# A change to a kernel

A Trainium2 kernel in raw Bass. Each change is traced through the code before it is run; then its result is given, and at the end why.

## The inputs

The reference program's inputs, by name, type and shape:

~~~text
L0_attn_x: float32 [8, 512, 128]
L0_attn_ln_g: float32 [128]
L0_attn_ln_b: float32 [128]
L0_attn_w_xproj: float32 [128, 192]
L0_attn_w_dt: float32 [64, 128]
L0_attn_b_dt: float32 [128]
L0_attn_A_log: float32 [128, 64]
L0_attn_D_ssm: float32 [128]
L0_attn_w_ssm_out: float32 [128, 128]
L0_attn_wq: float32 [128, 128]
L0_attn_wk: float32 [128, 32]
L0_attn_wv: float32 [128, 32]
L0_attn_wo: float32 [128, 128]
L0_attn_rel_bias: float32 [65, 16]
L0_attn_w_wm: float32 [128, 128]
L0_attn_b_wm: float32 [128]
L0_attn_episodic: float32 [1, 512, 16]
L0_attn_w_dc1: float32 [16, 64]
L0_attn_b_dc1: float32 [64]
L0_attn_w_dc2: float32 [64, 128]
L0_attn_b_dc2: float32 [128]
L0_attn_w_imp: float32 [128, 1]
L0_attn_b_imp: float32 [1]
L0_attn_w_conv: float32 [128, 4]
L0_attn_b_conv: float32 [128]
L0_ffn_kernel: float32 [128, 128]
L0_ffn_bias: float32 [128]
L0_ffn_a: float32 [128, 16]
L0_ffn_b: float32 [16, 128]
~~~

## The kernel

This version passes the check below. Parts that the changes do not touch are left out, as marked.

~~~python
from contextlib import ExitStack
import concourse.bass as bass
from concourse import mybir
F32 = mybir.dt.float32
BF16 = mybir.dt.bfloat16
ALU = mybir.AluOpType
ACT = mybir.ActivationFunctionType
AX = mybir.AxisListType
NB = 8
L = 512
D = 128
NT = L // 128
H, KVH, HD = 16, 4, 8
REP = H // KVH
W = 32
NBLK = L // W
HALO = W
LP = L + 2 * HALO
NS = 64
DTR = 64
SE = 512
CD = 16
TAPS = 4
RANK = 16
EPS = 1e-5
MASKED = -1.0e9
BIG = 3.0e38
UNITS = D // 2
PAIRS = UNITS // 2
GROUPS = UNITS // 4
RW_ATTN, RW_SSM, RW_CONV, RW_MEM, MEM_MIX = 0.2, 0.45, 0.15, 0.2, 0.3
ROUND = 12582912.0
RELPAD = 160
PRE = {n: i for i, n in enumerate(["xaT", "xnT", "dti", "dtpre", "B", "C", "q", "k", "v"])}
MEM = {n: i for i, n in enumerate(["es0", "conv", "es1", "pt0", "es2", "pt1", "es3", "pt2", "pt3"])}
TAIL = {n: i for i, n in enumerate(["proj", "back", "zT", "ffn"])}
N_PRE, N_MEM, N_TAIL = len(PRE), len(MEM), len(TAIL)
JOB_AT = {12: ("t", "back"), 14: ("p", "xaT"), 15: ("p", "xnT"), 17: ("t", "zT"), 18: ("t", "ffn"),
          22: ("p", "dti"), 23: ("p", "dtpre"), 27: ("p", "B"), 29: ("p", "C"), 31: ("m", "es0"),
          37: ("m", "conv"), 39: ("m", "es1"), 41: ("m", "pt0"), 44: ("m", "es2"), 47: ("m", "pt1"),
          48: ("m", "es3"), 51: ("p", "q"), 52: ("m", "pt2"), 55: ("m", "pt3"), 56: ("p", "k"),
          62: ("p", "v")}
EMPTY_LAG = 0
N_EARLY = 6
JOB_SLOT = {name: s for s, (_, name) in JOB_AT.items()}
AT = {
    "reduce": 3, "y_copy": 2, "project": 0, "proj_copy": 11, "residual": 13, "aggr2": 15, "root2": 13,
    "normalise2": 16, "output": 20,
    "ln_stats": 0, "ln_aggr": 2, "ln_root": 4, "ln_apply": 11, "scale_xn": 12, "softplus_exp": 23, "sum": 26,
    "softplus_logs": 25, "rounding": 27, "log1p": 25, "dt": 25, "u": 28, "high": 35, "r0": 36, "r1": 37,
    "mid": 41, "lo0": 41, "lo1": 43,
    "y_start": 5, "tanh": 37, "gate": 39,
}
SETUP_AT = 5
M_MAX_LAG, M_EXP_LAG, M_NORM_LAG = 1, 1, 4
SCORES_AT = {33 * k // 10: k for k in range(NBLK)}
BIAS_LAG, EXP_LAG, INV_LAG, NORM_LAG, PT_LAG, PT_COPY_LAG, PV_LAG, AO_COPY_LAG = 2, (3, 4), 6, 5, 10, 10, 12, 12
AHEAD = 2
def block_at(s, lag):
    return SCORES_AT.get(s - lag)
def memory_tile_at(s, lag):
    fam, name = JOB_AT.get(s - lag, ("", ""))
    return int(name[2]) if name[:2] == "es" else None
LN = {n: i + 1 for i, n in enumerate(
    ["stats", "aggr", "ve", "r", "vr", "vrr", "ve2", "r2", "xa", "xn"])}
N_LN = len(LN)
SP = {n: i + 1 for i, n in enumerate(
    ["abs", "relu", "exp", "sum", "ln", "lost", "log1p", "dt", "u", "hi0", "hi1", "r0", "r1", "mid0",
     "mid1", "lo0", "lo1"])}
N_SP = len(SP)
CV = {n: i + 1 for i, n in enumerate(["v", "tanh", "cs"])}
N_CV = len(CV)
L2 = {n: i + 1 for i, n in enumerate(["x1", "stats", "aggr", "ve", "r", "z"])}
N_L2 = len(L2)
N_PARTS_DMA = 24
N_PROJ = 3 + 4 + REP
N_Q_DMA = KVH * REP
N_V_DMA = 12
def hybrid_block_kernel(nc, x, ln_g, ln_b, w_xproj, w_dt, b_dt, A_log, D_ssm, w_ssm_out, wq, wk, wv,
                        wo, rel_bias, w_wm, b_wm, episodic, w_dc1, b_dc1, w_dc2, b_dc2, w_conv,
                        b_conv, ffn_w, ffn_bias, ffn_a, ffn_b, rel_dram, out):
    ctx = ExitStack()
    with ctx:
        def sb(name, shape, dt=F32):
            return ctx.enter_context(nc.sbuf_tensor(name, shape, dt))
        def sem(name):
            return ctx.enter_context(nc.semaphore(name))
        bank = [ctx.enter_context(nc.psum_tensor(f"bank{i}", [128, 512], F32)) for i in range(8)]
        dtP, uP, yP, sP, ptP, jobP = bank[0:2], bank[2:4], bank[4], bank[5], bank[6], bank[7]
        ident = sb("ident", [128, 128])
        sel_bc = sb("sel_bc", [96, GROUPS, 2, NS], BF16)
        sel_red = sb("sel_red", [128, GROUPS, 32])
        mhalf = sb("mhalf", [128, NT])
        eps_t = sb("eps_t", [128, NT])
        w_dti = sb("w_dti", [D, DTR])
# ... lines 96 to 112 left out
        alog2 = sb("alog2", [D, 2, NS])
        A_rep = sb("A_rep", [128, UNITS])
        epi = sb("epi", [128, 4, CD])
        w_dc1_s = sb("w_dc1_s", [CD, 64])
# ... lines 117 to 122 left out
        wf = sb("wf", [D, D])
        wf_abs = sb("wf_abs", [D, D])
        wmax = sb("wmax", [D, 1])
        wmax1 = sb("wmax1", [1, 1])
        ones_row = sb("ones_row", [1, 128])
        wsc = sb("wsc", [128, 4])
        W2 = sb("W2", [D, D])
        fa = sb("fa", [D, RANK])
        faT = sb("faT", [RANK, D])
        fb = sb("fb", [RANK, D])
        bias_row = sb("bias_row", [1, D])
        x_sb = sb("x_sb", [128, NB, NT, D])
        st = sb("st", [128, NT, 6])
        mv = sb("mv", [128, NT, 2])
        ve = sb("ve", [128, NT])
        rr = sb("rr", [128, NT])
        vr = sb("vr", [128, NT])
        rr2 = sb("rr2", [128, NT])
        xa = sb("xa", [128, NT, D])
        xn = sb("xn", [128, NT, D])
        xaT = [sb(f"xaT{p}", [D, LP]) for p in range(2)]
        xnT = sb("xnT", [D, L])
        B2 = [sb(f"B2_{p}", [128, L]) for p in range(2)]
        C2 = [sb(f"C2_{p}", [128, L]) for p in range(2)]
        sp_e, sp_r = (t[:, :, :].rearrange("p t d -> p (t d)") for t in (xn, xa))
        sp_l = sb("sp_l", [D, L])
        sp_t = sb("sp_t", [D, L])
        uv = sb("uv", [D, L])
        kn = uv[0:KVH * HD, :]
        dti, dtv, res = sp_l[0:DTR, :], sp_t, (sp_e, sp_r)
        parts = [sb(f"parts{i}", [D, 3, L], BF16) for i in range(2)]
        spread = [[sb(f"spread{i}_{p}", [96, 4, L], BF16) for p in range(2)] for i in range(2)]
        qn = sb("qn", [H * HD, L])
        v_tok = sb("v_tok", [128, NT, KVH, 32])
        q4 = sb("q4", [128, NBLK, REP, W])
        k4 = sb("k4", [128, KVH, LP])
        vw = sb("vw", [3 * W, NBLK, KVH, 32])
        dA = sb("dA", [128, 4, L])
        dbx = sb("dbx", [128, 3, L])
        hst = sb("hst", [128, 4, L])
        prod = sb("prod", [128, 8, L])
        yT = sb("yT", [D, L])
        s_sb = sb("s_sb", [128, 2, KVH, 3 * W])
        nmax = sb("nmax", [128, 2, KVH])
        prob = sb("prob", [128, 4, KVH, 3 * W])
        psum_r = sb("psum_r", [128, 4, KVH])
        pinv = sb("pinv", [128, 4, KVH])
        probT = sb("probT", [3 * W, KVH, 128])
        ao4 = sb("ao4", [128, REP, L])
        mmx = sb("mmx", [128, NT])
        msum = sb("msum", [128, NT])
        minv = sb("minv", [128, NT])
        mprob = sb("mprob", [128, 2, SE])
        mprobT = sb("mprobT", [128, 4, L])
        epiT, hidT, decT = mprobT[0:CD, 0, :], mprobT[0:64, 1, :], mprobT[:, 2, :]
        cv_v = sb("cv_v", [D, L])
        cv_a = sb("cv_a", [D, L])
        cs = sb("cs", [D, L])
        fT = sb("fT", [D, L])
        x1 = sb("x1", [128, NT, D])
        outb = sb("outb", [128, NT, D])
        st2 = sb("st2", [128, NT, 6])
        mv2 = sb("mv2", [128, NT, 2])
        vz = sb("vz", [128, NT])
        rz = sb("rz", [128, NT])
        zT, z = fT, outb
        x_in = [sem(f"x_in{i}") for i in range(2)]
        w_first, w_in = sem("w_first"), sem("w_in")
        a_in = sem("a_in")
        rel_out, bias_in = sem("rel_out"), sem("bias_in")
        bias_done = sem("bias_done")
        pool_zeros = sem("pool_zeros")
        w_scaled = sem("w_scaled")
        const_ready = sem("const_ready")
        init = sem("init")
        dt_ready, u_ready = sem("dt_ready"), sem("u_ready")
        exp_done, dbx_done, scan_done = sem("exp_done"), sem("dbx_done"), sem("scan_done")
        prod_done, red_done, y_started, y_evac = sem("prod_done"), sem("red_done"), sem("y_started"), sem("y_evac")
        s_ready, s_max = sem("s_ready"), sem("s_max")
# ... lines 202 to 205 left out
        ln_step, sp_step, cv_step, l2_step = sem("ln_step"), sem("sp_step"), sem("cv_step"), sem("l2_step")
        parts_in, k_in, v_in = sem("parts_in"), sem("k_in"), sem("v_in")
        q0_in, q_in = sem("q0_in"), sem("q_in")
        m_max, m_exp, m_inv, m_norm = sem("m_max"), sem("m_exp"), sem("m_inv"), sem("m_norm")
        out_ready, out_done = sem("out_ready"), sem("out_done")
        COUNT = {"p": N_PRE, "m": N_MEM, "t": N_TAIL}
        INDEX = {"p": PRE, "m": MEM, "t": TAIL}
        def wait(eng, s, value):
            if isinstance(value, int) and value <= 0:
                return
            eng.wait_ge(s, value)
        def job_count(fam, B, name):
            return B * COUNT[fam] + INDEX[fam][name] + 1
        def column(v):
            return v.rearrange("(p a) -> p a", a=1)
        def job_bank(front, name):
            return bank[4 + PRE[name] % 4] if front else jobP
        def wait_job(eng, fam, B, name):
            wait(eng, ready[fam], job_count(fam, B, name))
# ... lines 225 to 232 left out
        def first(B):
            return isinstance(B, int) and B == 0
        def last(B):
            return isinstance(B, int) and B == NB - 1
        INIT = {n: i + 1 for i, n in enumerate(
# ... lines 238 to 241 left out
        N_FIRST_DMA, N_W_DMA = 13, 18
# ... lines 243 to 250 left out
        def wait_heads(eng, B):
            if first(B):
                eng.wait_ge(q0_in, 16 * N_Q_DMA)
            else:
                wait(eng, q_in, B * 16 * N_Q_DMA)
        def softplus_step(eng, B, name):
            steps = {"log1p": (sp_l, sp_l, sp_t, ALU.subtract),
                     "dt": (dtv, sp_l, sp_r, ALU.add),
                     "u": (uv, dtv, xnT, ALU.mult)}
            o, a, b, op = steps[name]
            wait(eng, sp_step, B * N_SP + SP[name] - 1)
# ... lines 262 to 274 left out
        def _(sp):
            def x_load(b):
                sp.dma_start(x_sb[:, b, :, :], x[b].rearrange("(t p) d -> p t d", p=128)) \
                    .then_inc(x_in[min(b, 1)], 16)
# ... lines 279 to 303 left out
            def body(B, p):
                if not first(B):
                    store(B - 1, 1 - p)
                if not last(B):
                    front(B + 1, 1 - p)
            def load_weights():
# ... lines 310 to 326 left out
            def front(B, p):
                wait(sp, u_ready, (B - 1) * UNITS)
                wait(sp, dt_ready, (B - 1) * UNITS)
                for part, made in enumerate(("hi", "mid", "lo")):
                    for i in range(2):
                        wait(sp, sp_step, B * N_SP + SP[f"{made}{i}"])
                        for c in range(4):
                            sp.dma_start(spread[i][p][32 * part:32 * part + 32, c, :],
                                         parts[i][32 * c:32 * c + 32, part, :]).then_inc(parts_in, 16)
                if not first(B):
                    spread_heads(sp, B)
                wait(sp, done["p"], job_count("p", B, "k"))
                for g in range(KVH):
                    sp.dma_start(k4[32 * g:32 * g + HD, g, HALO:HALO + L], kn[g * HD:(g + 1) * HD, :]) \
                        .then_inc(k_in, 16)
                if first(B):
                    load_weights()
                wait(sp, done["p"], job_count("p", B, "v"))
                for j in range(3):
                    for m in range(4):
                        blocks = [n for n in range(NBLK) if 0 <= n - 1 + j < NBLK and (n - 1 + j) % 4 == m]
                        t0 = (blocks[0] - 1 + j) // 4
                        sp.dma_start(vw[32 * j:32 * j + 32, blocks[0]:blocks[-1] + 1:4, :, :]
                                     .rearrange("p n g h -> p n (g h)"),
                                     v_tok[32 * m:32 * m + 32, t0:t0 + len(blocks), :, :]
                                     .rearrange("p t g h -> p t (g h)")).then_inc(v_in, 16)
            def store(B, p):
                wait(sp, out_ready, B + 1)
                dst = out[B] if isinstance(B, int) else out[bass.ds(B, 1)].rearrange("a l d -> (a l) d")
                sp.dma_start(dst.rearrange("(t p) d -> p t d", p=128), outb[:, :, :]).then_inc(out_done, 16)
# ... lines 357 to 359 left out
        def _(act):
            act.wait_ge(init, INIT["A_t"])
            for j in range(2):
                ins = nc.scalar.activation(A_rep[64 * j:64 * j + 64, :],
                                           jobP[64 * j:64 * j + 64, 0:D].rearrange("p (g j) -> p g j", j=2)[:, :, j],
                                           ACT.Exp)
            ins.then_inc(init, 1)
            act.wait_ge(init, INIT["A_e"])
            nc.scalar.activation(A_rep[:, :], A_rep[:, :], ACT.Copy, scale=-1.0).then_inc(init, 1)
            act.wait_ge(init, INIT["rel_t"])
            act.wait_ge(const_ready, 1)
            nc.scalar.activation(relpad[:, W:W + 2 * W + 1], jobP[0:H, 0:2 * W + 1], ACT.Copy,
                                 scale=-1.0).then_inc(init, 1)
            def setup_step(s):
                if s == 0:
                    act.wait_ge(w_in, 16 * N_W_DMA)
                    act.wait_ge(init, INIT["epi_t"])
                    nc.scalar.activation(epiT, jobP[0:CD, :], ACT.Copy).then_inc(init, 1)
                if s == 1:
                    act.wait_ge(init, INIT["hid"])
                    nc.scalar.activation(hidT, jobP[0:64, :], ACT.Gelu, bias=bdc1_col[:, :]).then_inc(init, 1)
                if s == 2:
                    act.wait_ge(init, INIT["dec"])
                    nc.scalar.activation(decT, jobP[:, :], ACT.Identity, bias=bdc2_col).then_inc(init, 1)
                    act.wait_ge(init, INIT["dec_c"])
                    nc.scalar.activation(decTs[:, :], decT, ACT.Copy, scale=float(D) ** -0.5).then_inc(init, 1)
                if s == 3:
                    act.wait_ge(init, INIT["dec_t"])
                    nc.scalar.activation(dec_m[:, :, :].rearrange("p c d -> p (c d)"), jobP[:, :], ACT.Copy,
                                         scale=RW_MEM * MEM_MIX).then_inc(init, 1)
                    nc.scalar.activation(wf_abs[:, :], wf[:, :], ACT.Abs).then_inc(init, 1)
                if s == 5:
                    act.wait_ge(init, INIT["w_bc"])
                    nc.scalar.activation(wsc[:, 0:1], jobP[:, 0:1], ACT.Copy).then_inc(init, 1)
                if s == 6:
                    act.wait_ge(init, INIT["fa_t"])
                    nc.scalar.activation(faT[:, :], jobP[0:RANK, 0:D], ACT.Copy).then_inc(init, 1)
            def scale_xn(B):
                wait(act, ln_step, B * N_LN + LN["xa"])
                for t in range(NT):
                    ins = nc.scalar.activation(xn[:, t, :], xa[:, t, :], ACT.Copy, scale=rr2[:, t:t + 1])
                ins.then_inc(ln_step, 1)
            def pre_job(name, B, p, front=False):
                job = job_bank(front, name)
                wait_job(act, "p", B, name)
                if name == "xaT":
                    ins = nc.scalar.activation(xaT[p][:, HALO:HALO + L], job[:, :], ACT.Copy)
                elif name == "xnT":
                    ins = nc.scalar.activation(xnT[:, :], job[:, :], ACT.Identity, bias=b_col, scale=g_col)
                elif name == "dti":
                    ins = nc.scalar.activation(dti[:, :], job[0:DTR, :], ACT.Copy)
                elif name in "BC":
                    ins = nc.scalar.activation((B2 if name == "B" else C2)[p][:, :], job[:, :], ACT.Copy)
                elif name == "dtpre":
                    nc.scalar.activation(sp_e[:, :], job[:, :], ACT.Abs, bias=bdt_col).then_inc(sp_step, 1)
                    nc.scalar.activation(sp_r[:, :], job[:, :], ACT.Relu, bias=bdt_col).then_inc(sp_step, 1)
                    act.wait_ge(sp_step, B * N_SP + SP["relu"])
                    act.sem_inc(done["p"], 1)
                    return
                elif name == "k":
                    ins = nc.scalar.activation(kn, job[0:KVH * HD, :], ACT.Copy)
                elif name == "v":
                    wait(act, v_in, B * 16 * N_V_DMA)
                    ins = nc.scalar.activation(v_tok[:, :, :, 0:HD].rearrange("p t g h -> p (t g) h"),
                                               job[:, 0:128].rearrange("p (a h) -> p a h", h=HD), ACT.Copy)
                else:
                    if not first(B):
                        wait_heads(act, B - 1)
                    ins = nc.scalar.activation(qn[:, :], job[:, :], ACT.Copy, scale=-float(HD) ** -0.5)
                ins.then_inc(done["p"], 1)
            def softplus_exp(B):
                wait(act, sp_step, B * N_SP + SP["relu"])
                nc.scalar.activation(sp_e[:, :], sp_e[:, :], ACT.Exp, scale=-1.0).then_inc(sp_step, 1)
            def softplus_logs(B):
                wait(act, sp_step, B * N_SP + SP["sum"])
                nc.scalar.activation(sp_l[:, :], sp_e[:, :], ACT.Ln, bias=1.0).then_inc(sp_step, 1)
            def high_parts(B):
                wait(act, parts_in, B * 16 * N_PARTS_DMA)
                wait(act, sp_step, B * N_SP + SP["u"])
                for i, v in enumerate((dtv, uv)):
                    nc.scalar.activation(parts[i][:, 0, :], v[:, :], ACT.Copy).then_inc(sp_step, 1)
            def mid_parts(B):
                wait(act, sp_step, B * N_SP + SP["r1"])
                for i in range(2):
                    nc.scalar.activation(parts[i][:, 1, :], res[i][:, :], ACT.Copy).then_inc(sp_step, 1)
            def front(B, p):
                scale_xn(B)
                for name in PRE:
                    if name == "B":
                        softplus_exp(B)
                        softplus_logs(B)
                    if name == "q":
                        high_parts(B)
                    if name == "k":
                        mid_parts(B)
                    pre_job(name, B, p, front=True)
                for s in range(AHEAD):
                    unit_exp(B, s)
            def unit_exp(B, s):
                i, q = divmod(s, 4)
                wait(act, dt_ready, B * UNITS + s + 1)
                wait(act, scan_done, B * UNITS + s - 3)
                g = GROUPS * q + i
                nc.scalar.activation(dA[:, s % 4, :], dtP[s % 2][:, :], ACT.Exp, scale=A_rep[:, g:g + 1]) \
                    .then_inc(exp_done, 1)
            def y_copy(B):
                wait(act, red_done, (B + 1) * GROUPS)
                nc.scalar.activation(yT[:, :], yP[:, :], ACT.Copy).then_inc(y_evac, 1)
            def probabilities(B, k, half):
                if half == 0:
                    wait(act, s_max, B * NBLK + k + 1)
                    wait(act, pt_ready, B * NBLK + k - 3)
                for g in (2 * half, 2 * half + 1):
                    ins = nc.scalar.activation(prob[:, k % 4, g, :], s_sb[:, k % 2, g, :], ACT.Exp,
                                               bias=nmax[:, k % 2, g:g + 1], scale=-1.0,
                                               accum_out=psum_r[:, k % 4, g:g + 1])
                if half == 1:
                    ins.then_inc(p_exp, 1)
            def probT_copy(B, k):
                wait(act, pt_ready, B * NBLK + k + 1)
                wait(act, pv_ready, B * NBLK + k)
                nc.scalar.activation(probT[:, :, :].rearrange("p g t -> p (g t)"), ptP[0:3 * W, :], ACT.Copy) \
                    .then_inc(pt_evac, 1)
            def ao_copy(B, k):
                wait(act, pv_ready, B * NBLK + k + 1)
                if k == 0:
                    wait(act, ready["t"], B * N_TAIL - N_TAIL + 1)
                nc.scalar.activation(ao4[:, :, k * W:(k + 1) * W],
                                     ptP[:, 0:128].rearrange("p (r q) -> p r q", r=REP), ACT.Copy).then_inc(ao_evac, 1)
            def mem_exp(B, t):
                wait(act, m_max, B * NT + t + 1)
                if t >= 2:
                    wait_job(act, "m", B, f"pt{t - 2}")
                ins = nc.scalar.activation(mprob[:, t % 2, :], jobP[:, :], ACT.Exp, bias=mmx[:, t:t + 1],
                                           accum_out=msum[:, t:t + 1])
                ins.then_inc(m_exp, 1)
                act.wait_ge(m_exp, B * NT + t + 1)
                act.sem_inc(done["m"], 1)
            def memT_copy(B, t):
                wait_job(act, "m", B, f"pt{t}")
                if t == 0:
                    wait(act, ready["t"], B * N_TAIL - N_TAIL + 1)
                nc.scalar.activation(mprobT[:, :, t * 128:(t + 1) * 128],
                                     jobP[:, :].rearrange("p (c t) -> p c t", c=4), ACT.Copy).then_inc(done["m"], 1)
            def conv_bias(B):
                wait_job(act, "m", B, "conv")
                nc.scalar.activation(cv_v[:, :], jobP[:, :], ACT.Identity, bias=bconv_col).then_inc(cv_step, 1)
                act.wait_ge(cv_step, B * N_CV + CV["v"])
                act.sem_inc(done["m"], 1)
            def conv_tanh(B):
                nc.scalar.activation(cv_a[:, :], cv_v[:, :], ACT.Tanh, scale=0.5).then_inc(cv_step, 1)
            def proj_copy(B):
                wait_job(act, "t", B, "proj")
                nc.scalar.activation(fT[:, :], jobP[:, :], ACT.Identity, bias=bwm_s[:, :]).then_inc(done["t"], 1)
            def zT_copy(B):
                wait_job(act, "t", B, "zT")
                nc.scalar.activation(zT[:, :], jobP[:, :], ACT.Copy).then_inc(done["t"], 1)
            def empty_job(fam, name, B, p):
                if fam == "p":
                    if not last(B):
                        pre_job(name, B + 1, 1 - p)
                elif name == "zT":
                    if not first(B):
                        zT_copy(B - 1)
                elif name == "conv":
                    conv_bias(B)
                elif name[:2] == "pt":
                    memT_copy(B, int(name[2]))
            def body(B, p):
                for s in range(UNITS):
                    if s + AHEAD < UNITS:
                        unit_exp(B, s + AHEAD)
                    elif not last(B):
                        unit_exp(B + 1, s + AHEAD - UNITS)
                    if first(B):
                        setup_step(s - SETUP_AT)
                    else:
                        if s == AT["y_copy"]:
                            y_copy(B - 1)
                        if s == AT["proj_copy"]:
                            proj_copy(B - 1)
                    for half in range(2):
                        k = block_at(s, EXP_LAG[half])
                        if k is not None:
                            probabilities(B, k, half)
                    k = block_at(s, PT_COPY_LAG)
                    if k is not None:
                        probT_copy(B, k)
                    k = block_at(s, AO_COPY_LAG)
                    if k is not None:
                        ao_copy(B, k)
                    t = memory_tile_at(s, M_EXP_LAG)
                    if t is not None:
                        mem_exp(B, t)
                    if s - EMPTY_LAG in JOB_AT:
                        empty_job(*JOB_AT[s - EMPTY_LAG], B, p)
                    if s == AT["tanh"]:
                        conv_tanh(B)
                    if not last(B):
                        if s == AT["scale_xn"]:
                            scale_xn(B + 1)
                        if s == AT["softplus_exp"]:
                            softplus_exp(B + 1)
                        if s == AT["softplus_logs"]:
                            softplus_logs(B + 1)
                        if s == AT["high"]:
                            high_parts(B + 1)
                        if s == AT["mid"]:
                            mid_parts(B + 1)
            def tail(B, p):
                y_copy(B)
                proj_copy(B)
                zT_copy(B)
            run_batches(act, front, body, tail)
        @block.tensor
        def _(pe):
            mm = nc.tensor.matmul
            def transposes(srcs, rows, step, job=jobP):
                for c, src in enumerate(srcs):
                    ins = nc.tensor.transpose(job[0:rows, c * step:(c + 1) * step], src, ident[:, :])
                return ins
# ... lines 581 to 587 left out
            def setup_step(s):
                if s == 0:
                    pe.wait_ge(w_in, 16 * N_W_DMA)
                    wait(pe, done["p"], job_count("p", 0, "v"))
                    transposes([epi[:, c, :] for c in range(4)], CD, 128).then_inc(init, 1)
                if s == 1:
                    pe.wait_ge(init, INIT["epi_c"])
                    mm(jobP[0:64, :], w_dc1_s[:, :], epiT, start=True, stop=True).then_inc(init, 1)
                if s == 2:
                    pe.wait_ge(init, INIT["gelu"])
                    mm(jobP[:, :], w_dc2_s[:, :], hidT, start=True, stop=True).then_inc(init, 1)
                if s == 3:
                    pe.wait_ge(init, INIT["dec_s"])
                    transposes([decT[:, c * 128:(c + 1) * 128] for c in range(4)], 128, 128).then_inc(init, 1)
                if s == 4:
                    pe.wait_ge(init, INIT["w_max"])
                    nc.tensor.transpose(jobP[0:1, 0:D], wmax[:, :], ident[:, :]).then_inc(init, 1)
                if s == 5:
                    pe.wait_ge(init, INIT["w_max1"])
                    mm(jobP[:, 0:1], ones_row[:, :], wmax1[:, :], start=True, stop=True).then_inc(init, 1)
                if s == 6:
                    pe.wait_ge(init, INIT["w_q3"])
                    nc.tensor.transpose(jobP[0:RANK, 0:D], fa[:, :], ident[:, :]).then_inc(init, 1)
                if s == 7:
                    pe.wait_ge(init, INIT["fa_c"])
                    mm(jobP[:, 0:D], faT[:, :], fb[:, :], start=True, stop=True).then_inc(init, 1)
                if s == 8:
                    pe.wait_ge(init, INIT["W2"])
                    pe.wait_ge(w_scaled, 2)
            before = [None]
            def fill(fam, B, name):
                if before[0] is not None:
                    f, b, n = before[0]
                    wait(pe, done[f], job_count(f, b, n))
            def filled(ins, fam, B, name):
                ins.then_inc(ready[fam], 1)
                before[0] = (fam, B, name)
            def pre_job(name, B, p, front=False):
                job = job_bank(front, name)
                if not front:
                    fill("p", B, name)
                elif PRE[name] >= 4:
                    pe.wait_ge(done["p"], PRE[name] - 3)
                if name == "xaT":
                    wait(pe, ln_step, B * N_LN + LN["xa"])
                    ins = transposes([xa[:, t, :] for t in range(NT)], 128, 128, job)
                elif name == "xnT":
                    wait(pe, ln_step, B * N_LN + LN["xn"])
                    ins = transposes([xn[:, t, :] for t in range(NT)], 128, 128, job)
                elif name == "dti":
                    wait(pe, done["p"], job_count("p", B, "xnT"))
                    ins = mm(job[0:DTR, :], w_dti[:, :], xnT[:, :], start=True, stop=True)
                elif name == "dtpre":
                    wait(pe, done["p"], job_count("p", B, "dti"))
                    ins = mm(job[:, :], w_dt_s[:, :], dti[:, :], start=True, stop=True)
                elif name in "BC":
                    w = w_B2 if name == "B" else w_C2
                    ins = mm(job[:, :], w[:, :, :].rearrange("d j n -> d (j n)"), xnT[:, :], start=True, stop=True)
                elif name == "k":
                    ins = mm(job[0:KVH * HD, :], wk_s[:, :], xaT[p][:, HALO:HALO + L], start=True, stop=True)
                elif name == "v":
                    for t in range(NT):
                        ins = mm(job[:, t * 32:(t + 1) * 32], xaT[p][:, HALO + t * 128:HALO + (t + 1) * 128],
                                 wv_s[:, :], start=True, stop=True)
                else:
                    ins = mm(job[:, :], wq_s[:, :], xaT[p][:, HALO:HALO + L], start=True, stop=True)
                filled(ins, "p", B, name)
            def unit_u(B, p, s):
                i, q = divmod(s, 4)
                wait(pe, dbx_done, B * UNITS + s - 1)
                mm(uP[s % 2][:, :], sel_bc[:, i, :, :].rearrange("k j n -> k (j n)"), spread[1][p][:, q, :],
                   start=True, stop=True).then_inc(u_ready, 1)
            def unit_dt(B, p, s):
                i, q = divmod(s, 4)
                if s == 0:
                    wait(pe, parts_in, (B + 1) * 16 * N_PARTS_DMA)
                wait(pe, exp_done, B * UNITS + s - 1)
                mm(dtP[s % 2][:, :], sel_bc[:, i, :, :].rearrange("k j n -> k (j n)"), spread[0][p][:, q, :],
                   start=True, stop=True).then_inc(dt_ready, 1)
            def front(B, p):
                for name in PRE:
                    if name == "q":
                        pe.wait_ge(const_ready, 3)
                    pre_job(name, B, p, front=True)
                for s in range(AHEAD):
                    unit_dt(B, p, s)
                unit_u(B, p, 0)
            def y_start(B, p):
                if first(B):
                    pe.wait_ge(w_scaled, 1)
                wait(pe, y_evac, B)
                mm(yP[:, :], ddiag[:, :], xaT[p][:, HALO:HALO + L], start=True, stop=False,
                   skip_group_check=True).then_inc(y_started, 1)
            def reduce_group(B, i):
                wait(pe, prod_done, B * PAIRS + 2 * i + 2)
                for q in range(4):
                    ins = mm(yP[32 * q:32 * q + 32, :], sel_red[:, i, :], prod[:, (i % 2) * 4 + q, :], start=False,
                             stop=(i == GROUPS - 1), skip_group_check=True)
                ins.then_inc(red_done, 1)
            def scores(B, p, k):
                if k == 0:
                    wait(pe, k_in, (B + 1) * 16 * KVH)
                    wait_heads(pe, B)
                wait(pe, s_max, B * NBLK + k)
                mm(sP[:, 0:KVH * 3 * W], q4[:, k, :, :].rearrange("p r q -> p (r q)"), k4[:, :, k * W:k * W + 3 * W],
                   start=True, stop=True).then_inc(s_ready, 1)
            def prob_transposes(B, k):
                wait(pe, p_norm, B * NBLK + k + 1)
                wait(pe, ao_evac, B * NBLK + k)
                for g in range(KVH):
                    ins = nc.tensor.transpose(ptP[0:3 * W, g * 128:(g + 1) * 128], prob[:, k % 4, g, :], ident[:, :])
                ins.then_inc(pt_ready, 1)
            def values(B, p, k):
                if k == 0:
# ... lines 702 to 722 left out
                    ins = transposes([mprob[:, t % 2, c * 128:(c + 1) * 128] for c in range(4)], 128, 128)
                filled(ins, "m", B, name)
            def project(B, p, n):
                if n == 0:
                    fill("t", B, "proj")
                    ins = mm(jobP[:, :], w_x[:, :], xaT[p][:, HALO:HALO + L], start=True, stop=False)
                elif n == 1:
                    wait(pe, cv_step, (B + 1) * N_CV)
                    ins = mm(jobP[:, :], cs_id[:, :], cs[:, :], start=False, stop=False)
                elif n < 6:
                    wait(pe, done["m"], job_count("m", B, "pt3"))
                    ins = mm(jobP[:, :], dec_m[:, n - 2, :], mprobT[:, n - 2, :], start=False, stop=False)
                elif n < 10:
                    wait(pe, ao_evac, (B + 1) * NBLK)
                    ins = mm(jobP[:, :], wo_p[:, n - 6, :], ao4[:, n - 6, :], start=False, stop=False)
                else:
                    wait(pe, y_evac, B + 1)
                    ins = mm(jobP[:, :], w_ssm[:, :], yT[:, :], start=False, stop=True)
                    filled(ins, "t", B, "proj")
            def tail_job(name, B, p):
                fill("t", B, name)
                if name == "back":
                    wait(pe, done["t"], job_count("t", B, "proj"))
                    ins = transposes([fT[:, t * 128:(t + 1) * 128] for t in range(NT)], 128, 128)
                elif name == "zT":
                    wait(pe, l2_step, B * N_L2 + L2["z"])
                    ins = transposes([z[:, t, :] for t in range(NT)], 128, 128)
                else:
                    wait(pe, done["t"], job_count("t", B, "zT"))
                    for t in range(NT):
                        mm(jobP[:, t * D:(t + 1) * D], zT[:, t * 128:(t + 1) * 128], W2[:, :], start=True,
                           stop=False)
                        ins = mm(jobP[:, t * D:(t + 1) * D], ones_row[:, :], bias_row[:, :], start=False, stop=True)
                filled(ins, "t", B, name)
            def body(B, p):
                before[0] = ("p", B, "v")
                for s in range(UNITS):
                    if s + AHEAD < UNITS:
                        unit_dt(B, p, s + AHEAD)
                    elif not last(B):
                        unit_dt(B + 1, 1 - p, s + AHEAD - UNITS)
                    if s < UNITS - 1:
                        unit_u(B, p, s + 1)
                    elif not last(B):
                        unit_u(B + 1, 1 - p, 0)
                    if first(B):
                        setup_step(s - SETUP_AT)
                    else:
                        if s == AT["reduce"]:
                            reduce_group(B - 1, GROUPS - 1)
                        if 0 <= s - AT["project"] < N_PROJ:
                            project(B - 1, 1 - p, s - AT["project"])
                    if s == AT["y_start"]:
                        y_start(B, p)
                    if s >= AT["reduce"] + 4 and (s - AT["reduce"]) % 4 == 0:
                        reduce_group(B, (s - AT["reduce"]) // 4 - 1)
                    k = block_at(s, 0)
                    if k is not None:
                        scores(B, p, k)
                    k = block_at(s, PT_LAG)
                    if k is not None:
                        prob_transposes(B, k)
                    k = block_at(s, PV_LAG)
                    if k is not None:
                        values(B, p, k)
                    tap = s - JOB_SLOT["conv"] + TAPS - 1
                    if 0 <= tap < TAPS:
                        conv_tap(B, p, tap)
                    fam, name = JOB_AT.get(s, ("", ""))
                    if fam == "t" and not first(B):
                        tail_job(name, B - 1, 1 - p)
                    if fam == "p" and not last(B):
                        pre_job(name, B + 1, 1 - p)
                    if fam == "m" and name != "conv":
                        mem_job(name, B, p)
                    if last(B) and 0 < s - JOB_SLOT["pt3"] <= N_EARLY:
                        project(B, p, s - JOB_SLOT["pt3"] - 1)
            def tail(B, p):
                for n in range(N_EARLY, N_PROJ - 1):
                    project(B, p, n)
                reduce_group(B, GROUPS - 1)
                project(B, p, N_PROJ - 1)
# ... lines 805 to 808 left out
        def _(dve):
            v = nc.vector
            dve.sem_inc(out_done, 1)
            def skip_diagonal():
                dve.wait_ge(const_ready, 1)
                dve.wait_ge(w_first, 16 * N_FIRST_DMA)
                v.tensor_scalar(ddiag[:, :], ident[:, :], dssm_col, None, ALU.mult).then_inc(w_scaled, 1)
            def finish_bias():
                dve.wait_ge(bias_in, 16 * 3 * REP)
                v.memset(bias3[:, 0, :, 0:W], -MASKED)
                v.memset(bias3[:, 2, :, 2 * W:3 * W], -MASKED).then_inc(bias_done, 1)
                dve.wait_ge(bias_done, 1)
            def setup_step(s):
                if s == 1:
                    dve.wait_ge(w_in, 16 * N_W_DMA)
                    v.tensor_scalar(wo_p[:, :, :], wo_p[:, :, :], RW_ATTN, None, ALU.mult)
                    v.tensor_scalar(w_ssm[:, :], w_ssm[:, :], RW_SSM, None, ALU.mult)
                    v.scalar_tensor_tensor(w_x[:, :], w_x[:, :], RW_MEM, ident[:, :], ALU.mult, ALU.add)
                    v.tensor_scalar(cs_id[:, :], ident[:, :], 0.5 * RW_CONV, None, ALU.mult)
                    v.tensor_scalar(bwm_s[:, :], bwm_col, RW_MEM, None, ALU.mult)
                    for k in range(TAPS):
                        ins = v.tensor_scalar(convdiag[:, k, :], ident[:, :], wconv_s[:, k:k + 1], None, ALU.mult)
                    ins.then_inc(w_scaled, 1)
                if s == 3:
                    dve.wait_ge(init, INIT["w_abs"])
                    v.tensor_reduce(wmax[:, :], wf_abs[:, :], AX.X, ALU.max).then_inc(init, 1)
                if s == 4:
                    dve.wait_ge(init, INIT["w_maxt"])
                    v.tensor_reduce(wmax1[:, :], jobP[0:1, 0:D], AX.X, ALU.max).then_inc(init, 1)
                if s == 5:
                    dve.wait_ge(init, INIT["w_c"])
                    v.reciprocal(wsc[:, 3:4], wsc[:, 0:1]).then_inc(init, 1)
                    dve.wait_ge(init, INIT["w_r"])
                    v.tensor_scalar(wsc[:, 1:2], wsc[:, 3:4], 7.0, None, ALU.mult)
                    v.tensor_scalar(wsc[:, 2:3], wsc[:, 0:1], 1.0 / 7.0, None, ALU.mult).then_inc(init, 1)
                    dve.wait_ge(init, INIT["w_s"])
                    v.tensor_scalar(wf_abs[:, :], wf[:, :], wsc[:, 1:2], ROUND, ALU.mult, ALU.add).then_inc(init, 1)
                    dve.wait_ge(init, INIT["w_q1"])
                    v.tensor_scalar(wf_abs[:, :], wf_abs[:, :], ROUND, 7.0, ALU.subtract, ALU.min).then_inc(init, 1)
                    dve.wait_ge(init, INIT["w_q2"])
                    v.tensor_scalar(wf_abs[:, :], wf_abs[:, :], -8.0, wsc[:, 2:3], ALU.max, ALU.mult).then_inc(init, 1)
                if s == 7:
                    dve.wait_ge(init, INIT["ab"])
                    v.tensor_tensor(W2[:, :], wf_abs[:, :], jobP[:, 0:D], ALU.add).then_inc(init, 1)
# ... lines 853 to 859 left out
            def ln_stats_there(B):
                dve.wait_ge(ln_step, B * N_LN + LN["stats"])
            def ln_aggr(B):
                for t in range(NT):
                    ins = v.bn_aggr(mv[:, t, :], st[:, t, :])
                ins.then_inc(ln_step, 1)
                dve.wait_ge(ln_step, B * N_LN + LN["aggr"])
                v.tensor_scalar(ve[:, :], mv[:, :, 1], EPS, None, ALU.add).then_inc(ln_step, 1)
            def xin(B):
                if isinstance(B, int):
                    return x_sb[:, B, :, :]
                return x_sb[:, bass.ds(B, 1), :, :].rearrange("p a t d -> p (a t) d")
            def ln_apply(B):
                dve.wait_ge(ln_step, B * N_LN + LN["r2"])
                for t in range(NT):
                    ins = v.tensor_scalar(xa[:, t, :], xin(B)[:, t, :], mv[:, t, 0:1], rr[:, t:t + 1], ALU.subtract,
                                          ALU.mult)
                ins.then_inc(ln_step, 1)
            def softplus_sum(B):
                dve.wait_ge(sp_step, B * N_SP + SP["exp"])
                v.tensor_scalar(sp_t[:, :], sp_e[:, :], 1.0, None, ALU.add).then_inc(sp_step, 1)
            def softplus_rounding(B):
                dve.wait_ge(sp_step, B * N_SP + SP["ln"])
                v.scalar_tensor_tensor(sp_t[:, :], sp_t[:, :], 1.0, sp_e[:, :], ALU.subtract, ALU.subtract) \
                    .then_inc(sp_step, 1)
            def front(B, p):
                ln_stats(B)
                ln_stats_there(B)
                ln_aggr(B)
                ln_apply(B)
                skip_diagonal()
                softplus_sum(B)
                softplus_rounding(B)
                for name in ("log1p", "dt", "u"):
                    softplus_step(v, B, name)
                for name in ("r0", "r1", "lo0", "lo1"):
                    part_step(v, B, name)
                finish_bias()
            def unit_input(B, p, s):
                if s == 0:
                    wait(dve, done["p"], job_count("p", B, "C"))
                wait(dve, u_ready, B * UNITS + s + 1)
                wait(dve, scan_done, B * UNITS + (s - 2 if s else 0))
                v.tensor_tensor(dbx[:, s % 3, :], uP[s % 2][:, :], B2[p][:, :], ALU.mult).then_inc(dbx_done, 1)
            def unit_scan(B, s):
                wait(dve, exp_done, B * UNITS + s + 1)
                wait(dve, dbx_done, B * UNITS + s + 1)
                wait(dve, prod_done, B * PAIRS + s // 2 - 1)
                v.tensor_tensor_scan(hst[:, s % 4, :], dA[:, s % 4, :], dbx[:, s % 3, :], 0.0, ALU.mult,
                                     ALU.add).then_inc(scan_done, 1)
            def scores_there(B, k):
                wait(dve, s_ready, B * NBLK + k + 1)
                wait(dve, p_exp, B * NBLK + k - 1)
            def bias_and_max(B, k):
                row = 0 if k == 0 else 2 if k == NBLK - 1 else 1
                for g in range(KVH):
                    ins = v.tensor_tensor_reduce(s_sb[:, k % 2, g, :], sP[:, g * 3 * W:(g + 1) * 3 * W],
                                                 bias3[:, row, g, :], 1.0, BIG, ALU.add, ALU.min,
                                                 nmax[:, k % 2, g:g + 1])
                ins.then_inc(s_max, 1)
            def inverse_sums(B, k):
                wait(dve, p_exp, B * NBLK + k + 1)
                wait(dve, p_norm, B * NBLK + k - 3)
                v.reciprocal(pinv[:, k % 4, :], psum_r[:, k % 4, :]).then_inc(p_inv, 1)
            def mem_max(B, t):
                wait_job(dve, "m", B, f"es{t}")
                v.tensor_reduce(mmx[:, t:t + 1], jobP[:, :], AX.X, ALU.max, negate=True).then_inc(m_max, 1)
            def mem_norm(B, t):
                wait(dve, m_exp, B * NT + t + 1)
                v.reciprocal(minv[:, t:t + 1], msum[:, t:t + 1]).then_inc(m_inv, 1)
                dve.wait_ge(m_inv, B * NT + t + 1)
                v.tensor_scalar(mprob[:, t % 2, :], mprob[:, t % 2, :], minv[:, t:t + 1], None, ALU.mult) \
                    .then_inc(m_norm, 1)
            def conv_gate(B):
                wait(dve, cv_step, B * N_CV + CV["tanh"])
                wait(dve, ready["t"], B * N_TAIL - N_TAIL + 1)
                v.scalar_tensor_tensor(cs[:, :], cv_a[:, :], 1.0, cv_v[:, :], ALU.add, ALU.mult).then_inc(cv_step, 1)
            def residual(B):
                wait_job(dve, "t", B, "back")
                v.tensor_tensor(x1[:, :, :], jobP[:, :].rearrange("p (t d) -> p t d", t=NT), xin(B), ALU.add) \
                    .then_inc(l2_step, 1)
                dve.wait_ge(l2_step, B * N_L2 + L2["x1"])
                dve.sem_inc(done["t"], 1)
                for t in range(NT):
                    ins = v.bn_stats(st2[:, t, :], x1[:, t, :])
                ins.then_inc(l2_step, 1)
            def stats2_there(B):
                dve.wait_ge(l2_step, B * N_L2 + L2["stats"])
            def aggr2(B):
                for t in range(NT):
                    ins = v.bn_aggr(mv2[:, t, :], st2[:, t, :])
                ins.then_inc(l2_step, 1)
                dve.wait_ge(l2_step, B * N_L2 + L2["aggr"])
                v.tensor_scalar(vz[:, :], mv2[:, :, 1], EPS, None, ALU.add).then_inc(l2_step, 1)
            def normalise2(B):
                wait(dve, l2_step, B * N_L2 + L2["r"])
                wait(dve, out_done, B * 16 + 1)
                for t in range(NT):
                    ins = v.tensor_scalar(z[:, t, :], x1[:, t, :], mv2[:, t, 0:1], rz[:, t:t + 1], ALU.subtract,
                                          ALU.mult)
                ins.then_inc(l2_step, 1)
            def output(B):
# ... lines 962 to 966 left out
            def body(B, p):
                for s in range(UNITS):
                    if s == AT["ln_aggr"] and not last(B):
                        ln_stats_there(B + 1)
                    k = block_at(s, BIAS_LAG)
                    if k is not None:
                        scores_there(B, k)
                    if s == AT["aggr2"] and not first(B):
                        stats2_there(B - 1)
                    unit_input(B, p, s)
                    if s >= 1:
                        unit_scan(B, s - 1)
                    if first(B):
                        setup_step(s - SETUP_AT)
                    k = block_at(s, BIAS_LAG)
                    if k is not None:
                        bias_and_max(B, k)
                    k = block_at(s, INV_LAG)
                    if k is not None:
                        inverse_sums(B, k)
                    t = memory_tile_at(s, M_MAX_LAG)
                    if t is not None:
                        mem_max(B, t)
                    t = memory_tile_at(s, M_NORM_LAG)
                    if t is not None:
                        mem_norm(B, t)
                    if s == AT["gate"]:
                        conv_gate(B)
                    if not first(B):
                        if s == AT["residual"]:
                            residual(B - 1)
                        if s == AT["aggr2"]:
                            aggr2(B - 1)
                        if s == AT["normalise2"]:
                            normalise2(B - 1)
                        if s == AT["output"]:
                            output(B - 1)
                    if not last(B):
                        if s == AT["ln_stats"]:
                            ln_stats(B + 1)
                        if s == AT["ln_aggr"]:
                            ln_aggr(B + 1)
                        if s == AT["ln_apply"]:
                            ln_apply(B + 1)
                        if s == AT["sum"]:
                            softplus_sum(B + 1)
                        if s == AT["rounding"]:
                            softplus_rounding(B + 1)
                unit_scan(B, UNITS - 1)
            def tail(B, p):
                residual(B)
                stats2_there(B)
                aggr2(B)
                normalise2(B)
                output(B)
            run_batches(dve, front, body, tail)
        @block.gpsimd
        def _(pool):
# ... lines 1025 to 1062 left out
            def ln_root_step(B, n):
                o, a, b, op = ((rr, ve[:, :], mhalf, ALU.pow), (vr, mv[:, :, 1], rr, ALU.mult),
                               (vr, vr[:, :], rr, ALU.mult), (vr, vr[:, :], eps_t, ALU.add),
                               (rr2, vr[:, :], mhalf, ALU.pow))[n]
                wait(pool, ln_step, B * N_LN + LN["ve"] + n)
                g.tensor_tensor(o[:, :], a, b[:, :], op).then_inc(ln_step, 1)
            def front(B, p):
                for n in range(5):
                    ln_root_step(B, n)
                other_constants()
                spread_heads(pool, B)
            def pair_product(B, p, m):
                wait(pool, scan_done, B * UNITS + 2 * m + 2)
                if m % 2 == 0:
                    wait(pool, red_done, B * GROUPS + m // 2 - 1)
                g.tensor_tensor(prod[:, 2 * (m % 4):2 * (m % 4) + 2, :], hst[:, 2 * (m % 2):2 * (m % 2) + 2, :],
                                C2[p][:, :].unsqueeze(1).to_broadcast([128, 2, L]), ALU.mult).then_inc(prod_done, 1)
            def prob_norm(B, k):
                wait(pool, p_inv, B * NBLK + k + 1)
                g.tensor_tensor(prob[:, k % 4, :, :], prob[:, k % 4, :, :],
                                pinv[:, k % 4, :].unsqueeze(2).to_broadcast([128, KVH, 3 * W]), ALU.mult) \
                    .then_inc(p_norm, 1)
            def root2(B):
                wait(pool, l2_step, B * N_L2 + L2["ve"])
                g.tensor_tensor(rz[:, :], vz[:, :], mhalf[:, :], ALU.pow).then_inc(l2_step, 1)
            def body(B, p):
                for s in range(UNITS):
                    if s % 2 == 1:
                        pair_product(B, p, s // 2)
                    k = block_at(s, NORM_LAG)
                    if k is not None:
                        prob_norm(B, k)
                    if not first(B):
                        if s == AT["root2"]:
                            root2(B - 1)
                    if not last(B):
                        if 0 <= s - AT["ln_root"] < 5:
                            ln_root_step(B + 1, s - AT["ln_root"])
                        for name in ("log1p", "dt", "u"):
                            if s == AT[name]:
                                softplus_step(g, B + 1, name)
                        for name in ("r0", "r1", "lo0", "lo1"):
                            if s == AT[name]:
                                part_step(g, B + 1, name)
            def tail(B, p):
                root2(B)
            run_batches(pool, front, body, tail)
_INS = ["L0_attn_x", "L0_attn_ln_g", "L0_attn_ln_b", "L0_attn_w_xproj", "L0_attn_w_dt", "L0_attn_b_dt",
# ... lines 1111 to 1114 left out
def kernel(**inputs):
# ... lines 1116 to 1121 left out
    for name in _INS:
        a = _np.ascontiguousarray(inputs[name])
        arrays[f"in_{name}_dram"] = a
        args.append(nc.dram_tensor(f"in_{name}_dram", a.shape, _mybir.dt.from_np(a.dtype), kind="ExternalInput").ap())
    rel_dram = nc.dram_tensor("rel_table", [H, W, RELPAD], F32, kind="Internal").ap()
    out = nc.dram_tensor("out_0_dram", (NB, L, D), F32, kind="ExternalOutput").ap()
# ... lines 1128 to 1131 left out
~~~

## The check

Each version is built for the chip and then run in the instruction-level simulator with its race detector on. The run must end, and the outputs must be finite and agree with the reference within bounds. A version can fail by a data race, a semaphore race, a deadlock, NaN or inf, wrong values, a read of memory that it has not written, or a refusal by the build. The simulator fills memory that was never written with NaN and refuses most reads of bytes that still belong to an earlier tile.

## Change 1, to the kernel above

~~~diff
--- before.py
+++ after.py
@@ -55,7 +55,7 @@
 M_MAX_LAG, M_EXP_LAG, M_NORM_LAG = 1, 1, 4
 SCORES_AT = {33 * k // 10: k for k in range(NBLK)}
 BIAS_LAG, EXP_LAG, INV_LAG, NORM_LAG, PT_LAG, PT_COPY_LAG, PV_LAG, AO_COPY_LAG = 2, (3, 4), 6, 5, 10, 10, 12, 12
-AHEAD = 2
+AHEAD = 1
 def block_at(s, lag):
     return SCORES_AT.get(s - lag)
 def memory_tile_at(s, lag):
@@ -157,7 +157,6 @@
         q4 = sb("q4", [128, NBLK, REP, W])
         k4 = sb("k4", [128, KVH, LP])
         vw = sb("vw", [3 * W, NBLK, KVH, 32])
-        dA = sb("dA", [128, 4, L])
         dbx = sb("dbx", [128, 3, L])
         hst = sb("hst", [128, 4, L])
         prod = sb("prod", [128, 8, L])
@@ -458,9 +457,8 @@
             def unit_exp(B, s):
                 i, q = divmod(s, 4)
                 wait(act, dt_ready, B * UNITS + s + 1)
-                wait(act, scan_done, B * UNITS + s - 3)
                 g = GROUPS * q + i
-                nc.scalar.activation(dA[:, s % 4, :], dtP[s % 2][:, :], ACT.Exp, scale=A_rep[:, g:g + 1]) \
+                nc.scalar.activation(dtP[s % 2][:, :], dtP[s % 2][:, :], ACT.Exp, scale=A_rep[:, g:g + 1]) \
                     .then_inc(exp_done, 1)
             def y_copy(B):
                 wait(act, red_done, (B + 1) * GROUPS)
@@ -661,7 +659,7 @@
                 i, q = divmod(s, 4)
                 if s == 0:
                     wait(pe, parts_in, (B + 1) * 16 * N_PARTS_DMA)
-                wait(pe, exp_done, B * UNITS + s - 1)
+                wait(pe, scan_done, B * UNITS + s - 1)
                 mm(dtP[s % 2][:, :], sel_bc[:, i, :, :].rearrange("k j n -> k (j n)"), spread[0][p][:, q, :],
                    start=True, stop=True).then_inc(dt_ready, 1)
             def front(B, p):
@@ -757,14 +755,14 @@
             def body(B, p):
                 before[0] = ("p", B, "v")
                 for s in range(UNITS):
+                    if s < UNITS - 1:
+                        unit_u(B, p, s + 1)
+                    elif not last(B):
+                        unit_u(B + 1, 1 - p, 0)
                     if s + AHEAD < UNITS:
                         unit_dt(B, p, s + AHEAD)
                     elif not last(B):
                         unit_dt(B + 1, 1 - p, s + AHEAD - UNITS)
-                    if s < UNITS - 1:
-                        unit_u(B, p, s + 1)
-                    elif not last(B):
-                        unit_u(B + 1, 1 - p, 0)
                     if first(B):
                         setup_step(s - SETUP_AT)
                     else:
@@ -905,7 +903,7 @@
                 wait(dve, exp_done, B * UNITS + s + 1)
                 wait(dve, dbx_done, B * UNITS + s + 1)
                 wait(dve, prod_done, B * PAIRS + s // 2 - 1)
-                v.tensor_tensor_scan(hst[:, s % 4, :], dA[:, s % 4, :], dbx[:, s % 3, :], 0.0, ALU.mult,
+                v.tensor_tensor_scan(hst[:, s % 4, :], dtP[s % 2][:, :], dbx[:, s % 3, :], 0.0, ALU.mult,
                                      ALU.add).then_inc(scan_done, 1)
             def scores_there(B, k):
                 wait(dve, s_ready, B * NBLK + k + 1)
~~~

### Trace

1. The hunks.
 - `AHEAD` goes from 2 to 1. It sets how far ACT `unit_exp` and PE `unit_dt` run ahead, in `front` and `body`.
 - SBUF `dA` (4 × 2 KiB per partition) goes away.
 - `unit_exp` writes in place to `dtP[s % 2]` (banks 0, 1) and loses `wait(act, scan_done, B * UNITS + s - 3)`.
 - `unit_dt` waits on `scan_done` instead of `exp_done`, with the same count.
 - PE `body` issues `unit_u` before `unit_dt`.
 - `unit_scan` reads `dtP[s % 2]` in PSUM instead of `dA`.

2. Are the new operands legal? The Trainium skill's PSUM page lets ScalarE read PSUM and write 4-byte dtypes there; `dtP` is F32. It limits a VectorE instruction to one tensor input from PSUM. The scan has `dtP` in PSUM and `dbx` in SBUF, with `hst` in SBUF. Each tile is 512 fp32, one bank. Legal.

3. Can two engines meet in a `dtP` bank? Unit 0 uses bank 0: PE writes, `dt_ready`=1, ACT exponentiates, `exp_done`=1, DVE scans after `wait(dve, exp_done, B * UNITS + s + 1)`, `scan_done`=1. Unit 2 returns to bank 0 with `wait(pe, scan_done, ... + s - 1)` = 1, so scan 0 has finished, and through it exp 0. Unit 33 waits for 32, which covers scan 31 on bank 1. Unit 0 of batch 1 waits for 63, which covers scan 62 on bank 0. The front jobs use `bank[4 + ...]`. Closed by the new wait.

4. Does ACT lose an order with the removed `scan_done` wait? The wait protected `dA`, now absent. The order also reaches ACT indirectly: at step s, `unit_exp(s+1)` waits for dt s+1, which waited for `scan_done` = s. The former wait at that step, for exp s+2, asked for s-1. The indirect order is at least as strong.

5. Does the shorter lead deadlock? At step s, PE `unit_u(s+1)` needs `dbx_done` = s, given by DVE step s-1. `unit_dt(s+1)` needs scan s-1, given at DVE step s after `unit_input(s)`, whose u was issued at PE step s-1. That scan needs exp s-1, issued by ACT at step s-2. At s = 0, dt 1 needs a count of 0. At s = 10, DVE setup 5 waits for ACT setup 5, behind exp 11 and dt 11, which need scan 9; DVE issues scan 9 before that setup. At s = 63, dt 0 of the next batch needs scan 62, issued at DVE step 63. In the next body, dt 1 needs scan 63, issued after the DVE loop. No cycle shows in printed lines. The swap keeps u s+1 from sitting behind dt's new wait.

6. What else did the old PE order supply? `unit_u` reads `spread[1][p]` and waits only for `dbx_done`. The sole printed wait by PE for those DMA writes is in `unit_dt`: `if s == 0: wait(pe, parts_in, (B + 1) * 16 * N_PARTS_DMA)`. In `front`, `unit_dt(B, p, 0)` still comes before `unit_u(B, p, 0)`, so batch 0 has `parts_in` ≥ 384 before its first u. In the old body, `unit_dt(1, 1, 0)` came at s = 62 and `unit_u(1, 1, 0)` at s = 63, so 768 had been awaited.

7. In the new body with B = 0, s = 63, `unit_u(1, 1, 0)` is first and `unit_dt(1, 1, 0)` follows. The matmul reads `spread[1][1][:, 0, :]` with `parts_in` awaited by PE only to 384. Writers are SP's `dma_start(spread[i][p][...])` in `front(1, 1)`, each incrementing `parts_in`.

8. Does another wait carry that completion to PE? `dbx_done` ≥ 63 carries batch 0's inputs. ACT's `high_parts(1)` waits for 384, batch 0's DMAs. PE's `fill` waits on `done["p"]`; ACT's jobs q and v wait for `wait_heads` of batch 0 and `v_in` of earlier batches. SP issues the k DMAs after the spread DMAs, but PE waits for `k_in` only at the next body's `scores`, and issue order would not establish spread completion anyway: the DMA page says completion is not FIFO per issuing engine. `part_step`, `mem_job` and `run_batches` are partly left out; they are not relied on. On the printed lines no path exists.

9. Would values fail first? The last parts are made at pool step 43, about twenty steps earlier, so the bytes probably land in time. The missing order remains on every schedule: the DMA write and matmul read of `spread[1][1]` are unordered.

10. Ranking: the in-place PSUM chain closes through `scan_done`; the lead causes no visible cycle. The unguarded first `unit_u` of batch 1 is the certain fault, since its `parts_in` wait now follows it. The forecast is a data race on `spread[1]`, met at the end of batch 0, ahead of any NaN or wrong value.

Verdict before the run: it fails with a data race (chance of passing: 5 in 100).

### Result

The version failed with a data race.

~~~text
RaceCondition: Single-core race (core 0)
READ(spread1_1) without proper synchronization with prior op WRITE(spread1_1) that updates parts_in to 464, but this READ only waited on parts_in >= 384. The prior op is SDMA packets on HWDGE queue of SP (qSPDynamicHW) engines 0,1,2,3,4,5,6,7,8,9,10,11,12,13,14,15 (#99 on engine 0).
Prior Instruction I-164 :  SP DMACopy wait:S[sp_step]>=28 out=[dt.bfloat16@spread1_1_set:[[2048, 32], [1, 512]]] in=[dt.bfloat16@parts1_set:[[1536, 32], [1, 512]]] queue=qSPDynamicHW mode=Copy oob_is_err=True cce_op=AluOpType.bypass single_packet=False ant_dge_precooked=False  update:S[parts_in]+=16
Current Instruction I-3135 :  PE Matmult wait:S[dbx_done]>=63 out=[dt.float32@bank2_set:[[512, 128], [1, 512]]] in=[dt.bfloat16@spread1_1_set:[[2048, 96], [1, 512]], dt.bfloat16@sel_bc_set:[[2048, 96], [1, 128]]] start_tensor_calc=True stop_tensor_calc=True tile_size=(128, 128) tile_position=(0, 0)  update:S[u_ready]++1
~~~

## Trying a fix

Steps 6 and 7 found this: the `I-3135` matmul (`dbx_done` >= 63) is `unit_u(1, 1, 0)`, covered by `parts_in` >= 384; `I-164` raises it to 464. A repair must supply 768 before that read. A wait inside `unit_u` guards every caller and keeps the new order.

~~~diff
--- before.py
+++ after.py
@@ -653,4 +653,6 @@
             def unit_u(B, p, s):
                 i, q = divmod(s, 4)
+                if s == 0:
+                    wait(pe, parts_in, (B + 1) * 16 * N_PARTS_DMA)
                 wait(pe, dbx_done, B * UNITS + s - 1)
                 mm(uP[s % 2][:, :], sel_bc[:, i, :, :].rearrange("k j n -> k (j n)"), spread[1][p][:, q, :],
~~~

The first `unit_u` of each batch now waits for all 24 spread DMAs, which orders later units too. The count equals the one in `unit_dt`, so no new target appears. A deadlock is unlikely: the last part is made at step 43 and none of it needs the u at step 63. Batch 2's increments follow `high_parts`, which waits for 768. The remaining risk is a second fault in the in-place `dtP` chain, hidden so far by the stop at batch 1. Chance of passing: 90 in 100.

The patched version passed the check.

The run confirms that the wait in `unit_u` ends the race and that no second fault shows in the in-place `dtP` chain; the patched version was not run on a chip. The patch cures the fault. It keeps the whole change and gives up only the issue of the first u of a batch before its spread DMAs have landed. The printed lines allow another mend, which was not run: issue `unit_dt` before `unit_u` where the two calls are for unit 0 of the next batch.

## Why change 1 failed

The deciding rule is the message's: a read must be ordered after the DMA write, here through a wait that counts its completion. The Trainium skill's DMA page agrees that only the full count shows that the data landed.

Before the change `AHEAD = 2` put `unit_dt` of unit 0, with its wait, a step before the read. With `AHEAD = 1` both calls fall at s = 63, and the swap then puts the read first; either edit alone would have left the wait ahead of the read. A chip could read bytes not yet landed; whether timing would expose it is not run.

The trace in hindsight. Steps 6 to 8 decided it, and the message bears them out.

Step 8 set aside `part_step`, `mem_job` and `run_batches` as partly left out. The message settles that nothing hidden there ordered this pair. Step 9 rests on slot distance for "the bytes probably land in time", which no run shows. The deadlock check of step 5 agrees with the patched version, which keeps the in-place PSUM chain and passed the check.

To carry over. When a change can alter the order of two issue calls on one engine, by a swap, a different lead or both together, check every place where they meet, the batch boundary included, for a call that relied on a semaphore wait held only inside the other.
